# A change to a kernel

A Trainium2 kernel in raw Bass. Each change is traced through the code before it is run; then its result is given, and at the end why.

## The inputs

From the reference program:

~~~python
kernel_name = 'mk_adaln_d2_jaxref_r8_3477c4'
~~~

The reference program's inputs, by name, type and shape:

~~~text
L0_attn_x: float32 [8, 512, 128]
L0_attn_Wq: float32 [128, 128]
L0_attn_bq: float32 [128]
L0_attn_Wk: float32 [128, 128]
L0_attn_bk: float32 [128]
L0_attn_Wv: float32 [128, 128]
L0_attn_bv: float32 [128]
L0_attn_Wo: float32 [128, 128]
L0_attn_bo: float32 [128]
L0_attn_conv_w: float32 [8, 1, 3]
L0_attn_conv_b: float32 [8]
L0_ffn_g1: float32 [128]
L0_ffn_be1: float32 [128]
L0_ffn_mix_w: float32 [128, 128]
L0_ffn_mix_b: float32 [128]
L0_ffn_g2: float32 [128]
L0_ffn_be2: float32 [128]
L0_ffn_router_w: float32 [128, 8]
L0_ffn_w1: float32 [8, 128, 512]
L0_ffn_b1: float32 [8, 512]
L0_ffn_w2: float32 [8, 512, 128]
L0_ffn_b2: float32 [8, 128]
L0_c: float32 [8, 128]
L0_wmod: float32 [128, 768]
L1_attn_in_proj_w: float32 [512, 128]
L1_attn_conv_w: float32 [256, 1, 4]
L1_attn_conv_b: float32 [256]
L1_attn_x_proj_w: float32 [288, 256]
L1_attn_dt_proj_w: float32 [256, 256]
L1_attn_dt_proj_b: float32 [256]
L1_attn_A_log: float32 [256, 16]
L1_attn_D: float32 [256]
L1_attn_out_proj_w: float32 [128, 256]
L1_ffn_router_w: float32 [128, 8]
L1_ffn_router_b: float32 [8]
L1_ffn_w_c_fc: float32 [8, 128, 512]
L1_ffn_b_c_fc: float32 [8, 1, 512]
L1_ffn_w_gate: float32 [8, 128, 512]
L1_ffn_b_gate: float32 [8, 1, 512]
L1_ffn_w_c_proj: float32 [8, 512, 128]
L1_ffn_b_c_proj: float32 [8, 1, 128]
L1_c: float32 [8, 128]
L1_wmod: float32 [128, 768]
~~~

## The kernel

This version passes the check below. Parts that the changes do not touch are left out, as marked.

~~~python
from contextlib import ExitStack
import numpy as np
import concourse.bass as bass
from concourse import mybir
from concourse.alu_op_type import AluOpType as ALU
F32, BF16, F16, I32, U32 = mybir.dt.float32, mybir.dt.bfloat16, mybir.dt.float16, mybir.dt.int32, mybir.dt.uint32
ACT = mybir.ActivationFunctionType
AX = mybir.AxisListType
B, S, D = 8, 512, 128
P = 128
NT = S // P
HEADS, HD = 8, 16
TOPK = int(S * 0.2)
SCALE = 0.25 * 1.25
W_LO, W_HI = 25.0, 31.0
E, F = 8, 512
FC = F // P
DI, NS = 256, 16
DC = DI // P
CAP = int(1.2 * 2 * S // E)
SLOTS = E * CAP
CHUNKS = (SLOTS + P - 1) // P
PICKS = 2 * NT
LN_EPS = 1e-5
BIG = 1e30
Q_PART = (0, 0, 0, 1, 1, 1, 2, 2)
K_PART = (0, 1, 2, 0, 1, 2, 0, 1)
LOG1P = (0.99999999, -0.49999893, 0.3332971, -0.24951616, 0.19663274, -0.15269667, 0.10543624, -0.05637361,
         0.01954253, -0.00317606)
TILES = NT * HEADS
GROUPS = 4
GT = TILES // GROUPS
GUESS = 0.87
SIGNS = 3
SLOPE = 1.0 / 143.0
ROUNDS = 5
WIN_LO, WIN_HI = TOPK - 8, TOPK - 1
MIDDLE = (WIN_LO + WIN_HI) / 2.0
FULL = (TOPK + 7) // 8
class Signal:
    def __init__(self, sem, per, unit, lag, fresh):
        self.sem, self.per, self.unit, self.lag = sem, per, unit, lag
        self.when, self.fresh = [], fresh
    def up(self, ins):
        ins.then_inc(self.sem, self.unit)
        self.fresh.append(self)
        return ins
    def at(self, b, i=0):
        assert b * self.per + i >= 0
        return self.sem, (b * self.per + i + 1) * self.unit
    def known(self, value):
        n = value // self.unit
        return self.when[n - 1] if n <= len(self.when) else None
    def all(self, b):
        return self.at(b, self.per - 1)
class Own:
    def __init__(self, eng, sem):
        self.eng, self.sem, self.n = eng, sem, 0
    def up(self, ins):
        ins.then_inc(self.sem, 1)
        self.n += 1
        return self.n
    def settle(self):
        self.eng.wait_ge(self.sem, self.n)
def build_program(nc, A, out):
    with ExitStack() as ctx:
        emit(nc, ctx, A, out)
def emit(nc, ctx, A, out):
    sb = lambda name, shape, dt=F32: ctx.enter_context(nc.sbuf_tensor(name, shape, dt))
    ps = lambda name, shape, dt=F32: ctx.enter_context(nc.psum_tensor(name, shape, dt))
    pe, act, dve, pool, sp = nc.tensor, nc.scalar, nc.vector, nc.gpsimd, nc.sync
    sem = lambda name: ctx.enter_context(nc.semaphore("s_" + name))
    fresh, signals = [], {}
    def sig(name, per=1, unit=1, lag=None):
        one = Signal(sem(name), per, unit, lag or (0.1 if unit == 1 else 2.8), fresh)
        signals[one.sem.name] = one
        return one
    od, oa = Own(dve, sem("dve")), Own(act, sem("act"))
    s_rare = sem("rare")
    ident = sb("ident", [P, P]); ones_block = sb("ones_block", [P, P])
    onehot = sb("onehot", [3 * 32, 32, P], BF16)
    stacker = sb("stacker", [E, 3 * 32])
    fold = sb("fold", [P, 32])
    zero_bf = sb("zero_bf", [P, S], BF16)
    iota_rev = sb("iota_rev", [P, NT, E])
    halfs = sb("halfs", [P, NT])
    minus_big = sb("minus_big", [P, P], BF16)
    ones_col = sb("ones_col", [P, 1])
    upto = sb("upto", [P, P], BF16); ones_bf = sb("ones_bf", [P, P], BF16)
    base = sb("base", [P, PICKS, E]); spare = sb("spare", [P, PICKS], U32)
    slots = nc.dram_tensor("slots", (SLOTS + PICKS * P, D), F32, kind="Internal").ap()
    results = nc.dram_tensor("results", (CHUNKS * P, D), F32, kind="Internal").ap()
    places = sb("places", [P, 8 * FULL])
    EARLY = (("Wq", [P, P]), ("Wk", [P, P]), ("Wv", [P, P]), ("WoA", [P, P]), ("WoB", [P, P]), ("Wo", [P, P]),
             ("bq", [P, 1]), ("bk", [P, 1]), ("bv", [P, 1]), ("bo", [P, 1]), ("attn_cb", [P, 1]), ("attn_cw", [P, 3]),
             ("cT", [P, 2, B]), ("A_log", [P, DC, NS]))
    LATER = (("mix_w", [P, P]), ("g1", [P, 1]), ("be1", [P, 1]), ("g2", [P, 1]), ("be2", [P, 1]), ("mix_b", [P, 1]),
# ... lines 98 to 111 left out
    WF = [sb(f"WF_{s}", [P, F]) for s in range(2)]; WG = [sb(f"WG_{s}", [P, F]) for s in range(2)]
    WP = [sb(f"WP_{s}", [P, FC, D]) for s in range(2)]
# ... lines 114 to 116 left out
    def up_at(b, layer, e):
        return upw[e % 2].at(b, (e // 2, 4 + 2 * (e // 2) + 1)[layer])
    def down_at(b, layer, e):
        return downw[e % 2].at(b, 4 * layer + e // 2)
    def sp_up_weights(m):
        layer, e = m // E % 2, m % E
        if m >= 2 * E * B:
            return
        for t, name in (((W1, "w1"),), ((WF, "wfc"), (WG, "wgate")))[layer]:
            upw[e % 2].up(sp.dma_start(t[e % 2][:], A[name][e]))
    def sp_down_weights(m):
        layer, e = m // E % 2, m % E
        if m >= 2 * E * B:
            return
        downw[e % 2].up(sp.dma_start(WP[e % 2][:], A[("w2", "wproj")[layer]][e]))
    class Space:
        def __init__(self, name, norms):
            self.nrm = sb(name + "_nrm", [P, NT, D])
            self.stats = sb(name + "_stats", [P, NT, 6]); self.mv = sb(name + "_mv", [P, NT, 2])
            self.rstd = sb(name + "_rstd", [P, NT]); self.vpe = sb(name + "_vpe", [P, NT])
            self.hT = sb(name + "_hT", [P, S])
            self.c = [sb(f"{name}_c{i}", [P, S]) for i in range(3)]
            self.bank = [ps(f"ps_{name}{i}", [P, S]) for i in range(4)]
            self.norms = norms
            self.var, self.rooted = sig(name + "_var", norms), sig(name + "_rooted", norms)
            self.normal, self.turned = sig(name + "_normal", norms * NT), sig(name + "_turned", norms)
            self.normed = sig(name + "_normed", norms)
    att, rest = Space("att", 1), Space("rest", 5)
    in_tiles = lambda t: t[:].rearrange("p (a b) -> p a b", b=P)
    xr = [sb(f"xr{i}", [P, NT, D]) for i in range(3)]
    xin, sent = [sig(f"xin{i}", 1, 16) for i in range(3)], sig("sent", 1, 16)
    z16 = sb("z16", [P, 2 * GT, S], F16)
    wmod = z16[:].rearrange("p i t -> p (i t)").bitcast(F32)[:, 0:12 * P].rearrange("p (l n) -> p l n", l=2)
    QT = sb("QT", [P, S]); KT = sb("KT", [P, S])
    both_parts = sb("both_parts", [P, 2, 3, S], BF16)
    parts, parts2 = both_parts[:, 0], both_parts[:, 1]
    ctx_ = both_parts[:].rearrange("p a b t -> p (a b t)").bitcast(F32)[:, 0:2 * S].rearrange("p (a t) -> p a t", a=2)
    qk = sb("qk", [P, 2, HEADS, S], BF16)
    qs, ks = qk[:, 0], qk[:, 1]
    Vp = sb("Vp", [P, NT, HEADS, 32])
    Qpad = sb("Qpad", [P, NT, HEADS, 4, HD], BF16)
    gsum = sb("gsum", [P, S])
    wmask = sb("wmask", [P, TILES, S], BF16)
    zs = [z16[:].rearrange("p i t -> p (i t)").bitcast(F32)[:, n * S:(n + 1) * S] for n in range(6)]
    prob, tsc, pT = zs[0:2], zs[2:4], [t.rearrange("p (a b) -> p a b", b=P) for t in zs[4:6]]
    best = [sb(f"best{u}", [P, 8 * FULL]) for u in range(2)]; pick = sb("pick", [P, 8 * FULL])
    general = att.c[0]
    g_ = {n: sb("g_" + n, [P, TILES]) for n in ("t", "c", "tl", "cl", "th", "ch", "tn", "d", "r", "rank", "v", "bad", "tneg")}
    gi = {n: sb("gi_" + n, [P, TILES], I32) for n in ("over", "under")}
    flagf = sb("flagf", [1, GROUPS, GT + 1]); flag = sb("flag", [1, GROUPS, GT + 1], I32)
    km = sb("km", [P, 1]); gram = sb("gram", [P, P])
    pool_pad = sb("pool_pad", [P, S + 2])
    mx, nmx, rsum, rrec = (sb(n, [P, NT, HEADS]) for n in ("mx", "nmx", "rsum", "rrec"))
    rexp = sb("rexp", [P, HEADS, 32]); och = sb("och", [P, 2, P])
    k_ps, q_ps, v_ps, kt, qt = sig("k_ps"), sig("q_ps"), sig("v_ps"), sig("kt"), sig("qt")
    centred, kturned, krows, gram_ps, gramd = sig("centred"), sig("kturned"), sig("krows"), sig("gram_ps"), sig("gramd")
    qturned, gq_ps, qgq, len_ps, lens, roots = sig("qturned"), sig("gq_ps"), sig("qgq"), sig("len_ps"), sig("lens"), sig("roots")
    splitted, bounced, stacked = sig("splitted", 2), sig("bounced", 12, 16, 3.5), sig("stacked", 22, 16, 6.0)
    raw, zed = sig("raw", TILES), sig("zed", TILES)
    aim, signed, counted = sig("aim", 1 + GROUPS * (ROUNDS - 1)), sig("signed", GROUPS * (ROUNDS - 1) * SIGNS), sig("counted", GROUPS)
    tallied, ranked = sig("tallied", GROUPS), sig("ranked", GROUPS)
    below, masked, weighed, gathered = sig("below", TILES), sig("masked", TILES), sig("weighed", TILES), sig("gathered", TILES)
    summed, folded, keyed = sig("summed", GROUPS), sig("folded", GROUPS), sig("keyed", GROUPS)
    pooled, pool_ps, padded = sig("pooled"), sig("pool_ps"), sig("padded")
    scored, emph, expd = sig("scored", TILES), sig("emph", TILES), sig("expd", TILES)
    pturned, carried, mixed = sig("pturned", TILES), sig("carried", TILES), sig("mixed", TILES)
    shared, shareT, chosen, divided = sig("shared", NT), sig("shareT", NT), sig("chosen", NT), sig("divided", NT)
    proj_ps, projected, outT, attended = sig("proj_ps"), sig("projected"), sig("outT"), sig("attended")
# ... lines 185 to 189 left out
    CT = hfc[0][0:E]
# ... lines 191 to 209 left out
    spreadsB = nc.dram_tensor("spreads", (NS, S), F32, kind="Internal").ap()
# ... lines 211 to 241 left out
    def pool_setup():
        built.up(pool.memset(ident[:], 0.0)); pool.wait_ge(*built.at(0, 0))
        built.up(pool.affine_select(out=ident[:], in_=ident[:], compare_op=ALU.not_equal, fill=1.0, base=0,
                                    pattern=[[-1, P]], channel_multiplier=1))
        built.up(pool.memset(halfs[:], -0.5))
        built.up(pool.memset(ones_block[:], 1.0 / (S * W_LO))); pool.wait_ge(*built.at(0, 3))
        ob = ones_block[:].rearrange("p (g d) -> p g d", d=HD)
        built.up(pool.affine_select(out=ob, in_=ob, compare_op=ALU.is_ge, fill=0.0, base=0,
                                    pattern=[[-HD, HEADS], [0, HD]], channel_multiplier=1)); pool.wait_ge(*built.at(0, 4))
        built.up(pool.affine_select(out=ob, in_=ob, compare_op=ALU.is_ge, fill=0.0, base=HD - 1,
                                    pattern=[[HD, HEADS], [0, HD]], channel_multiplier=-1))
# ... lines 253 to 255 left out
        built.up(pool.affine_select(out=minus_big[:], in_=minus_big[:], compare_op=ALU.not_equal, fill=-BIG, base=0,
                                    pattern=[[-1, P]], channel_multiplier=1))
# ... lines 258 to 266 left out
        built.up(pool.affine_select(out=upto[:], in_=upto[:], compare_op=ALU.is_ge, fill=0.0, base=0,
                                    pattern=[[1, P]], channel_multiplier=-1))
        built.up(pool.iota(spare[:], pattern=[[P, PICKS]], base=SLOTS, channel_multiplier=1))
    def pool_one_hots():
        hot.up(pool.memset(onehot[:], 0.0)); pool.wait_ge(*hot.at(0, 0))
        hot.up(pool.memset(stacker[:], 0.0)); pool.wait_ge(*hot.at(0, 1))
        for a in range(3):
            hot.up(pool.affine_select(out=onehot[:], in_=onehot[:], compare_op=ALU.not_equal, fill=1.0, base=-32 * a,
                                      pattern=[[-1, 32], [0, P]], channel_multiplier=1)); pool.wait_ge(*hot.at(0, 2 + 2 * a))
            hot.up(pool.affine_select(out=stacker[:], in_=stacker[:], compare_op=ALU.not_equal, fill=1.0, base=32 * a,
                                      pattern=[[-1, 96]], channel_multiplier=1)); pool.wait_ge(*hot.at(0, 3 + 2 * a))
    def act_setup():
        act.wait_ge(*loaded.all(0))
        siluc.up(act.activation(wts["cT"][:], wts["cT"][:], ACT.Silu))
        siluc.up(act.activation(Aneg[:], wts["A_log"][:], ACT.Exp))
    def pe_setup():
        pe.wait_ge(*loaded.all(0))
        pe.wait_ge(*siluc.at(0, 0))
        for l in range(2):
            for j in range(6):
                mm = pe.matmul(att.bank[l][:, j * B:(j + 1) * B], wmod[:, l, j * P:(j + 1) * P], wts["cT"][:, l, :], start=True, stop=True)
            modp.up(mm)
        bop.up(pe.matmul(att.bank[3][:, 0:1], wts["Wo"][:], wts["bv"][:], start=True, stop=True))
# ... lines 290 to 316 left out
    def pe_late():
        turnedP.up(pe.transpose(rest.bank[0][:, 0:E], wts["bproj"][:], ident[0:E, 0:E]))
    def dve_late():
        gbs.up(dve.tensor_scalar(gbh[:], modT[1][:, :, 5], 0.5, None, ALU.mult))
        dve.wait_ge(*turnedP.at(0))
        gbs.up(dve.tensor_tensor(gbb[:], modT[1][:, :, 5:6].broadcast_to([P, B, E]),
                                 rest.bank[0][:, 0:E].rearrange("p (a e) -> p a e", a=1).broadcast_to([P, B, E]), ALU.mult))
    def started(eng):
        eng.wait_ge(*built.all(0))
        eng.wait_ge(*cleared.all(0))
        eng.wait_ge(*ready.all(0))
        eng.wait_ge(*loaded.all(0))
    def pe_norm(w, b, k):
        for j in range(NT):
            yield w.normal.at(b, k * NT + j)
            pe.wait_ge(*w.normal.at(b, k * NT + j))
            mm = pe.transpose(in_tiles(w.bank[0])[:, j, :], w.nrm[:, j, :], ident[:])
        w.turned.up(mm)
        yield 1.32
    def act_norm(w, b, k, scale, shift, dst):
        yield w.turned.at(b, k)
        act.wait_ge(*w.turned.at(b, k))
        w.normed.up(act.activation(dst[:], w.bank[0][:], ACT.Identity, bias=shift, scale=scale))
        yield 0.81
    def dve_norm(w, b, k, src):
        for j in range(NT):
            od.up(dve.bn_stats(w.stats[:, j, :], src[:, j, :]))
            yield 0.26
        od.settle()
# ... lines 346 to 348 left out
        od.settle()
        w.var.up(dve.tensor_scalar(w.vpe[:], w.mv[:, :, 1], LN_EPS, None, ALU.add))
        yield 0.21
        yield w.rooted.at(b, k)
        dve.wait_ge(*w.rooted.at(b, k))
        for j in range(NT):
            w.normal.up(dve.tensor_scalar(w.nrm[:, j, :], src[:, j, :], w.mv[:, j, 0:1], w.rstd[:, j:j + 1],
                                          ALU.subtract, ALU.mult))
            yield 0.36
    def pool_norm(w, b, k):
        yield w.var.at(b, k)
        pool.wait_ge(*w.var.at(b, k))
        w.rooted.up(pool.tensor_tensor(w.rstd[:], w.vpe[:], halfs[:], ALU.pow))
        yield 1.06
    def dve_split(src, dst, res, last):
        od.up(dve.tensor_copy(dst[:, 0, :], src)); od.settle()
        od.up(dve.tensor_tensor(res, src, dst[:, 0, :], ALU.subtract)); od.settle()
        od.up(dve.tensor_copy(dst[:, 1, :], res)); od.settle()
        last.up(dve.tensor_tensor(dst[:, 2, :], res, dst[:, 1, :], ALU.subtract))
    def sp_stack(b, half):
        yield splitted.at(b, half)
        sp.wait_ge(*splitted.at(b, half))
        if b or half:
            yield stacked.at(b, 11 * half - 1)
            sp.wait_ge(*stacked.at(b, 11 * half - 1))
        for n, src in ((0, parts), (1, parts2)):
            for a in range(3):
                bounced.up(sp.dma_start(A["bounce"][n, a].rearrange("d (h t) -> h d t", h=HEADS), src[:, a, :]))
                yield 0.45
        yield bounced.at(b, 6 * half + 5)
        sp.wait_ge(*bounced.at(b, 6 * half + 5))
        if half:
            yield below.all(b)
            sp.wait_ge(*below.all(b))
        elif b:
            yield scored.all(b - 1)
            sp.wait_ge(*scored.all(b - 1))
        for c in range(0, 8, 3):
            here = K_PART[c:c + 3]
            stacked.up(sp.dma_start(ks[c * HD:(c + len(here)) * HD].rearrange("p h t -> p (h t)"),
                                    A["bounce"][0, 0:len(here)].rearrange("a d x -> (a d) x")))
            yield 0.45
        for c, a in enumerate(Q_PART):
            stacked.up(sp.dma_start(qs[c * HD:(c + 1) * HD].rearrange("p h t -> p (h t)"), A["bounce"][1, a]))
            yield 0.45
    def pe_prepare(b):
        bk = att.bank
        yield from pe_norm(att, b, 0)
        yield att.normed.at(b)
        pe.wait_ge(*att.normed.at(b))
        k_ps.up(pe.matmul(bk[0][:], wts["Wk"][:], att.hT[:], start=True, stop=True))
        yield 1.09
        q_ps.up(pe.matmul(bk[1][:], wts["Wq"][:], att.hT[:], start=True, stop=True))
        yield 1.09
        for j in range(NT):
            mm = pe.matmul(bk[2][:, j * P:(j + 1) * P], att.hT[:, j * P:(j + 1) * P], wts["Wv"][:], start=True, stop=True)
        v_ps.up(mm)
        yield 1.32
        yield centred.at(b)
        pe.wait_ge(*centred.at(b))
        for j in range(NT):
            mm = pe.transpose(in_tiles(bk[0])[:, j, :], in_tiles(att.c[1])[:, j, :], ident[:])
        kturned.up(mm)
        yield 1.32
        yield krows.at(b)
        pe.wait_ge(*krows.at(b))
        for j in range(NT):
            mm = pe.matmul(bk[3][:, 0:P], att.nrm[:, j, :], att.nrm[:, j, :], start=j == 0, stop=j == NT - 1)
        gram_ps.up(mm)
        yield 1.32
        yield qt.at(b)
        pe.wait_ge(*qt.at(b))
        for j in range(NT):
            mm = pe.transpose(in_tiles(bk[0])[:, j, :], QT[:, j * P:(j + 1) * P], ident[:])
        qturned.up(mm)
        yield 1.32
        yield gramd.at(b)
        pe.wait_ge(*gramd.at(b))
        gq_ps.up(pe.matmul(bk[1][:], gram[:], QT[:], start=True, stop=True))
        yield 1.09
        yield qgq.at(b)
        pe.wait_ge(*qgq.at(b))
        len_ps.up(pe.matmul(bk[3][:], ones_block[:], att.c[0][:], start=True, stop=True))
        yield 1.09
        yield stacked.at(b, 10)
        pe.wait_ge(*stacked.at(b, 10))
    def act_prepare(b):
        bk, mod = att.bank, modT[0][:, b]
        yield from act_norm(att, b, 0, mod[:, 1:2], mod[:, 0:1], att.hT)
        yield k_ps.at(b)
        act.wait_ge(*k_ps.at(b))
        kt.up(act.activation(KT[:], bk[0][:], ACT.Identity, bias=wts["bk"][:]))
        yield 0.73
        yield q_ps.at(b)
        act.wait_ge(*q_ps.at(b))
        qt.up(act.activation(QT[:], bk[1][:], ACT.Identity, bias=wts["bq"][:], scale=SCALE))
        yield 0.73
        yield kturned.at(b)
        act.wait_ge(*kturned.at(b))
        krows.up(act.activation(att.nrm[:], in_tiles(bk[0]), ACT.Copy))
        yield 0.63
        yield lens.at(b)
        act.wait_ge(*lens.at(b))
        oa.up(act.activation(att.c[2][:], att.c[2][:], ACT.Ln)); oa.settle()
        yield 0.67
        roots.up(act.activation(att.c[2][:], att.c[2][:], ACT.Exp, scale=-0.5))
        yield 0.67
    def dve_prepare(b):
        bk, (c0, c1, c2) = att.bank, att.c
        yield xin[b % 3].at(b // 3)
        dve.wait_ge(*xin[b % 3].at(b // 3))
        yield from dve_norm(att, b, 0, xr[b % 3])
        yield kt.at(b)
# ... lines 462 to 465 left out
        yield 0.19
        centred.up(dve.tensor_scalar(c1[:], KT[:], km[:], None, ALU.add))
        yield 0.84
        yield centred.at(b)
        dve.wait_ge(*centred.at(b))
        if b:
            yield proj_ps.at(b - 1)
            dve.wait_ge(*proj_ps.at(b - 1))
        dve_split(c1[:], parts, c0[:], od)
        yield 1.75
        yield gram_ps.at(b)
        dve.wait_ge(*gram_ps.at(b))
        gramd.up(dve.tensor_tensor(gram[:], bk[3][:, 0:P], ones_block[:], ALU.mult))
        yield 0.33
        yield v_ps.at(b)
        dve.wait_ge(*v_ps.at(b))
        for j in range(NT):
            od.up(dve.tensor_copy(Vp[:, j, :, 0:HD], bk[2][:, j * P:(j + 1) * P].rearrange("p (h d) -> p h d", d=HD)))
            yield 0.26
        yield gq_ps.at(b)
        dve.wait_ge(*gq_ps.at(b))
        yield qt.at(b)
        dve.wait_ge(*qt.at(b))
        od.settle()
        qgq.up(dve.tensor_tensor(c0[:], bk[1][:], QT[:], ALU.mult))
        yield 0.73
        yield len_ps.at(b)
        dve.wait_ge(*len_ps.at(b))
        lens.up(dve.tensor_scalar(c2[:], bk[3][:], (S * W_LO) ** 2 / S, 2.0 ** -40, ALU.mult, ALU.max))
        yield 0.73
        yield qturned.at(b)
        dve.wait_ge(*qturned.at(b))
        qrow = bk[0][:].rearrange("p (j h d) -> p j h d", j=NT, d=HD)
        qres = c0[:].rearrange("p (j h d) -> p j h d", j=NT, d=HD)
        for j in range(NT):
            od.up(dve.tensor_copy(Qpad[:, j, :, 0], qrow[:, j]))
            yield 0.26
        od.settle()
        for j in range(NT):
            od.up(dve.tensor_tensor(qres[:, j], qrow[:, j], Qpad[:, j, :, 0], ALU.subtract))
            yield 0.26
        od.settle()
        for j in range(NT):
            od.up(dve.tensor_copy(Qpad[:, j, :, 1], qres[:, j]))
            yield 0.20
        od.settle()
        for j in range(NT):
            od.up(dve.tensor_tensor(Qpad[:, j, :, 2], qres[:, j], Qpad[:, j, :, 1], ALU.subtract))
            yield 0.27
        yield roots.at(b)
        dve.wait_ge(*roots.at(b))
        od.settle()
        od.up(dve.tensor_tensor(c2[:], QT[:], c2[:], ALU.mult)); od.settle()
        yield 0.73
        dve_split(c2[:], parts2, c0[:], splitted)
        yield 1.75
    def pe_raw(i, bank, stop):
        j, h = i % NT, i // NT
        return pe.matmul(bank[:], qs[:, h, j * P:(j + 1) * P], ks[:, h, :], start=True, stop=stop)
    def pe_refill(b, g):
        for i in range(g * GT, (g + 1) * GT):
            if i:
                yield zed.at(b, i - 1)
                pe.wait_ge(*zed.at(b, i - 1))
            raw.up(pe_raw(i, att.bank[0], True))
            yield 0.29
    def act_refill(b, g):
        if g >= 2:
            yield ranked.at(b, g - 2)
            act.wait_ge(*ranked.at(b, g - 2))
        for i in range(g * GT, (g + 1) * GT):
            yield raw.at(b, i)
            act.wait_ge(*raw.at(b, i))
            zed.up(act.activation(z16[:, i % (2 * GT), :], att.bank[0][:], ACT.Copy))
            yield 0.63
    def counts(k):
        return GT if k == ROUNDS - 1 else GT - SIGNS
    def act_search(b, g):
        for k in range(ROUNDS):
            for n in range(counts(k)):
                if k < ROUNDS - 1 and 0 < n <= SIGNS:
                    i = (g + 1) * GT - n
                    yield aim.at(b, 0 if k == 0 else 1 + g * (ROUNDS - 1) + k - 1)
                    act.wait_ge(*aim.at(b, 0 if k == 0 else 1 + g * (ROUNDS - 1) + k - 1))
                    yield zed.at(b, i)
                    act.wait_ge(*zed.at(b, i))
                    signed.up(act.activation(wmask[:, i, :], z16[:, i % (2 * GT), :], ACT.Sign, bias=g_["tneg"][:, i:i + 1],
                                             accum_out=g_["c"][:, i:i + 1]))
                    yield 0.94
    def dve_search(b, g):
        sl = slice(g * GT, (g + 1) * GT)
        v = {n: w[:, sl] for n, w in {**g_, **gi}.items()}
        for k in range(ROUNDS):
# ... lines 559 to 566 left out
            for n in range(counts(k)):
                i = g * GT + n
                if k == 0:
                    yield zed.at(b, i)
                    dve.wait_ge(*zed.at(b, i))
                od.up(dve.tensor_scalar(wmask[:, i, :], z16[:, i % (2 * GT), :], g_["t"][:, i:i + 1], None, ALU.is_ge, ALU.add,
                                        accum_out=g_["c"][:, i:i + 1]))
                yield 0.82
            if not last:
                yield signed.at(b, (g * (ROUNDS - 1) + k + 1) * SIGNS - 1)
                dve.wait_ge(*signed.at(b, (g * (ROUNDS - 1) + k + 1) * SIGNS - 1))
                od.settle()
                od.up(dve.tensor_scalar(v["c"][:, GT - SIGNS:GT], v["c"][:, GT - SIGNS:GT], float(S), 0.5, ALU.add, ALU.mult))
                yield 0.37
            od.settle()
# ... lines 582 to 672 left out
    def act_choice(b, g):
        yield gathered.at(b, (g + 1) * GT - 1)
        act.wait_ge(*gathered.at(b, (g + 1) * GT - 1))
        if g:
            yield folded.at(b, g - 1)
            act.wait_ge(*folded.at(b, g - 1))
        summed.up(act.activation(gsum[:], sums[:], ACT.Copy))
        yield 0.64
    def dve_rare(ins, n):
        ins.then_inc(s_rare, 1)
        dve.wait_ge(s_rare, n)
        return n + 1
    def dve_choice(b, g):
# ... lines 686 to 705 left out
        for i in range(lo, hi + 2):
# ... lines 707 to 711 left out
            if i < hi:
                u = i % 2
                yield below.at(b, i)
                dve.wait_ge(*below.at(b, i))
                if i - 2 in picked:
                    dve.wait_ge(od.sem, picked[i - 2])
# ... lines 718 to 742 left out
    def pool_choice(b, g):
        lo, hi = g * GT, (g + 1) * GT
        for i in range(lo, hi + 2):
            if lo <= i - 1 < hi:
                yield masked.at(b, i - 1)
                pool.wait_ge(*masked.at(b, i - 1))
                weighed.up(pool.tensor_scalar(wmask[:, i - 1, :], wmask[:, i - 1, :], W_HI - W_LO, W_LO, ALU.mult, ALU.add))
                yield 0.67
    def dve_guess(b):
        od.up(dve.memset(g_["t"][:], GUESS))
        for n, v in (("tl", -30.0), ("cl", float(S)), ("th", 30.0), ("ch", 0.0)):
            od.up(dve.memset(g_[n][:], v))
        aim.up(dve.memset(g_["tneg"][:], -GUESS))
        yield 0.7
    def pe_rescale(b):
        yield pooled.at(b)
        pe.wait_ge(*pooled.at(b))
        pool_ps.up(pe.matmul(att.bank[0][:], ones_block[:], att.c[0][:], start=True, stop=True))
        yield 1.09
    def act_rescale(b):
        yield pool_ps.at(b)
        act.wait_ge(*pool_ps.at(b))
        padded.up(act.activation(pool_pad[:, 1:S + 1], att.bank[0][:], ACT.Copy))
        yield 0.64
    def dve_rescale(b):
        c0, c1, c2 = att.c
        cw = wts["attn_cw"]
        for g in range(GROUPS):
            yield keyed.at(b, g)
            dve.wait_ge(*keyed.at(b, g))
        pooled.up(dve.tensor_copy(c0[:], c2[:]))
        yield 0.46
        yield bounced.at(b, 5)
        dve.wait_ge(*bounced.at(b, 5))
        dve_split(QT[:], parts2, c1[:], od)
        yield 1.75
        yield padded.at(b)
        dve.wait_ge(*padded.at(b))
        od.settle()
        od.up(dve.tensor_scalar(c0[:], pool_pad[:, 0:S], cw[:, 0:1], wts["attn_cb"][:], ALU.mult, ALU.add)); od.settle()
        yield 0.59
        od.up(dve.scalar_tensor_tensor(c1[:], pool_pad[:, 1:S + 1], cw[:, 1:2], c0[:], ALU.mult, ALU.add)); od.settle()
        yield 0.79
        od.up(dve.scalar_tensor_tensor(c2[:], pool_pad[:, 2:S + 2], cw[:, 2:3], c1[:], ALU.mult, ALU.add)); od.settle()
        yield 0.79
        od.up(dve.tensor_tensor(c1[:], KT[:], c2[:], ALU.mult)); od.settle()
        yield 0.73
        dve_split(c1[:], parts, c0[:], splitted)
        yield 1.75
    lbank, tbank, obank = att.bank[0:2], att.bank[2], att.bank[3]
    def pe_normalise(b, j):
        yield shared.at(b, j)
        pe.wait_ge(*shared.at(b, j))
        if j:
            yield chosen.at(b, j - 1)
            pe.wait_ge(*chosen.at(b, j - 1))
        for a in range(2):
            mm = pe.transpose(obank[:, (2 + a) * P:(3 + a) * P], rexp[:, 4 * a:4 * a + 4, :].rearrange("p h d -> p (h d)"), ident[:])
        shareT.up(mm)
        yield 0.66
    def pe_softmax(b):
        yield stacked.at(b, 21)
        pe.wait_ge(*stacked.at(b, 21))
        for i in range(TILES + 4):
            if i < TILES:
                j, h, u = i // HEADS, i % HEADS, i % 2
                if i >= 2:
                    yield emph.at(b, i - 2)
                    pe.wait_ge(*emph.at(b, i - 2))
                scored.up(pe.matmul(lbank[u][:], qs[:, h, j * P:(j + 1) * P], ks[:, h, :], start=True, stop=True))
                yield 0.29
            if 0 <= i - 3 < TILES:
                n = i - 3
                j, h, u = n // HEADS, n % HEADS, n % 2
                a, o = h // 4, 32 * (h % 4)
                yield carried.at(b, n)
                pe.wait_ge(*carried.at(b, n))
                if j:
                    yield divided.at(b, j - 1)
                    pe.wait_ge(*divided.at(b, j - 1))
                for kc in range(NT):
                    mm = pe.matmul(obank[o:o + 32, a * P:(a + 1) * P], Vp[:, kc, h, :], pT[u][:, kc, :], start=kc == 0, stop=kc == NT - 1)
                mixed.up(mm)
                yield 1.32
            if 0 <= i - 1 < TILES:
                n = i - 1
                yield expd.at(b, n)
                pe.wait_ge(*expd.at(b, n))
                if n:
                    yield carried.at(b, n - 1)
                    pe.wait_ge(*carried.at(b, n - 1))
                for kc in range(NT):
                    mm = pe.transpose(in_tiles(tbank)[:, kc, :], prob[n % 2][:, kc * P:(kc + 1) * P], ident[:])
                pturned.up(mm)
                yield 1.32
            if i >= 3 and (i - 3) % HEADS == HEADS - 1:
                yield from pe_normalise(b, (i - 3) // HEADS)
    def act_softmax(b):
        for i in range(TILES + 4):
            if 0 <= i - 1 < TILES:
                n = i - 1
                j, h, u = n // HEADS, n % HEADS, n % 2
                yield emph.at(b, n)
                act.wait_ge(*emph.at(b, n))
# ... lines 847 to 862 left out
    def dve_softmax(b):
        for i in range(TILES + 4):
            if i < TILES:
                j, h, u = i // HEADS, i % HEADS, i % 2
                yield scored.at(b, i)
                dve.wait_ge(*scored.at(b, i))
                if i >= 2:
                    yield expd.at(b, i - 2)
# ... lines 871 to 874 left out
            if i >= 3 and (i - 3) % HEADS == HEADS - 1:
                j = (i - 3) // HEADS
                yield expd.at(b, (j + 1) * HEADS - 1)
                dve.wait_ge(*expd.at(b, (j + 1) * HEADS - 1))
                if j:
                    yield shareT.at(b, j - 1)
# ... lines 881 to 891 left out
                yield mixed.at(b, (j + 1) * HEADS - 1)
                dve.wait_ge(*mixed.at(b, (j + 1) * HEADS - 1))
                divided.up(dve.tensor_tensor(ctx_[:, :, j * P:(j + 1) * P], obank[:, 0:2 * P].rearrange("p (a t) -> p a t", a=2),
                                             och[:], ALU.mult))
                yield 0.46
    def pe_project(b):
        bk = att.bank
# ... lines 899 to 910 left out
    def act_project(b):
        yield proj_ps.at(b)
        act.wait_ge(*proj_ps.at(b))
        projected.up(act.activation(att.c[0][:], att.bank[0][:], ACT.Identity, bias=gbo[:, b:b + 1], scale=modT[0][:, b, 2:3]))
        yield 0.82
    def dve_project(b):
        yield outT.at(b)
        dve.wait_ge(*outT.at(b))
        attended.up(dve.tensor_tensor(xr[b % 3][:], xr[b % 3][:], in_tiles(att.bank[1]), ALU.add))
        yield 0.72
    def pe_turn(src, bank):
        for j in range(NT):
            mm = pe.transpose(in_tiles(bank)[:, j, :], src[:, j, :], ident[:])
        return mm
    def pe_add(b, n):
        yield out0.at(b, n)
        pe.wait_ge(*out0.at(b, n))
        turned_back.up(pe_turn(in_tiles(rest.c[0]), rest.bank[1]))
        yield 1.25
    def dve_add(b, n):
        yield turned_back.at(b, 2 + n)
        dve.wait_ge(*turned_back.at(b, 2 + n))
        added.up(dve.tensor_tensor(xr[b % 3][:], xr[b % 3][:], in_tiles(rest.bank[1]), ALU.add))
        yield 0.72
    def dve_split_stacked(src, last):
        od.up(dve.tensor_copy(cpart[:], src)); od.settle()
        od.up(dve.tensor_tensor(cres[:], src, cpart[:], ALU.subtract)); od.settle()
        od.up(dve.tensor_copy(cmid[:], cres[:])); od.settle()
        od.up(dve.tensor_copy(cpart[32:64], cmid[32:64]))
        last.up(dve.tensor_tensor(cpart[64:96], cres[64:96], cmid[64:96], ALU.subtract))
    def pe_spread(e, bank):
        return pe.matmul(bank[:], onehot[:, e, :], cpart[:], start=True, stop=True)
    def pe_close(bank):
        return pe.matmul(bank[:], zero_bf[:, 0:P], zero_bf[:], start=False, stop=True)
    def bcast(v):
        return v[:].rearrange("p (j a) -> p j a", a=1).broadcast_to([P, NT, E])
    def dve_first_max(src, oh, vmax, scratch):
        od.up(dve.tensor_reduce(vmax[:], src[:], AX.X, ALU.max)); od.settle()
        od.up(dve.tensor_tensor(scratch[:], src[:], bcast(vmax), ALU.is_equal)); od.settle()
        od.up(dve.tensor_tensor(scratch[:], scratch[:], iota_rev[:], ALU.mult)); od.settle()
        od.up(dve.tensor_reduce(sv["m"][:], scratch[:], AX.X, ALU.max)); od.settle()
        od.up(dve.tensor_tensor(oh[:], scratch[:], bcast(sv["m"]), ALU.is_equal)); od.settle()
    def pe_router(name):
        for j in range(NT):
            mm = pe.matmul(rest.bank[2][:, j * E:(j + 1) * E], rest.hT[:, j * P:(j + 1) * P], wts[name][:], start=True, stop=True)
        return mm
    logits = rest.bank[2][:, 0:NT * E].rearrange("p (j e) -> p j e", e=E)
    def pe_mixture0(b):
        bk, (c0, c1, c2) = rest.bank, rest.c
# ... lines 960 to 990 left out
    def act_mixture0(b):
        c0, c1, c2 = rest.c
        mod = modT[0][:, b]
        yield from act_norm(rest, b, 0, mod[:, 4:5], mod[:, 3:4], c1)
        yield from act_norm(rest, b, 1, wts["g1"][:], wts["be1"][:], c0)
        yield from act_norm(rest, b, 2, wts["g2"][:], wts["be2"][:], rest.hT)
        yield expl.at(b, 0)
        act.wait_ge(*expl.at(b, 0))
        expld.up(act.activation(sm["p"][:], sm["t"][:], ACT.Exp))
        yield 0.27
    def dve_mixture0(b):
        bk, (c0, c1, c2) = rest.bank, rest.c
# ... lines 1003 to 1050 left out
        bk, n_all = rest.bank, E * FC
# ... lines 1052 to 1084 left out
        bk, n_all = rest.bank, E * FC
# ... lines 1086 to 1108 left out
    def dve_experts0(b):
        c0, c1, c2 = rest.c
        yield y0.at(b)
        dve.wait_ge(*y0.at(b))
        od.up(dve.tensor_tensor(c0[:], rest.bank[3][:], c2[:], ALU.add)); od.settle()
        yield 0.73
        out0.up(dve.tensor_scalar(c0[:], c0[:], modT[0][:, b, 5:6], None, ALU.mult))
        yield 0.53
        yield from dve_add(b, 0)
# ... lines 1118 to 1133 left out
        bk = rest.bank
# ... lines 1135 to 1169 left out
        bk = rest.bank
# ... lines 1171 to 1198 left out
        softe.up(act.activation(e, e, ACT.Exp, scale=-1.0))
        yield 1.10
    def dve_mamba(b):
        bk, c2 = rest.bank, rest.c[2]
# ... lines 1203 to 1243 left out
    def pool_mamba(b):
        yield from pool_norm(rest, b, 3)
        yield conved.at(b, DC - 1)
        pool.wait_ge(*conved.at(b, DC - 1))
        zeroed.up(pool.memset(rest.c[2][:], 0.0))
        yield 0.57
# ... lines 1250 to 1264 left out
        bk = rest.bank
# ... lines 1266 to 1292 left out
        bk = rest.bank
# ... lines 1294 to 1309 left out
        bk, (c0, c1, c2) = rest.bank, rest.c
# ... lines 1311 to 1376 left out
        bk = rest.bank
# ... lines 1378 to 1394 left out
        for n, bank in enumerate((bk[0], bk[1], bk[3])):
# ... lines 1396 to 1400 left out
        bk = rest.bank
# ... lines 1402 to 1407 left out
        for n, bank in enumerate((bk[0], bk[1], bk[3])):
# ... lines 1409 to 1414 left out
        bk = rest.bank
# ... lines 1416 to 1435 left out
        at = bk[1][:, 0:PICKS * E].rearrange("p (m e) -> p m e", e=E)
# ... lines 1437 to 1462 left out
    def pool_mixture1(b):
        yield from pool_norm(rest, b, 4)
        yield routed.at(b, 1)
        pool.wait_ge(*routed.at(b, 1))
        if b == 0:
            yield wiped.all(0)
            pool.wait_ge(*wiped.all(0))
        for m in range(PICKS):
            sent_in.up(pool.indirect_dma_start(slots, bass.IndirectOffsetOnAxis(ap=goes[:, m:m + 1], axis=0),
                                               rest.nrm[:, m % NT, :], None))
            yield 1.00
    def sp_mixture1(b):
        yield sent_in.all(b)
        sp.wait_ge(*sent_in.all(b))
        slotted.up(sp.dma_start(rowsS, slots[0:CHUNKS * P].rearrange("(c p) d -> p c d", p=P)))
        yield 0.45
    STEPS1 = E * FC + 9
    def pe_experts1(b):
        bk, n_all = rest.bank, E * FC
# ... lines 1482 to 1521 left out
        bk, n_all = rest.bank, E * FC
# ... lines 1523 to 1562 left out
        bk, n_all = rest.bank, E * FC
# ... lines 1564 to 1590 left out
    def pool_experts1(b):
        yield stored.at(b)
        pool.wait_ge(*stored.at(b))
        for m in range(PICKS):
            fetched.up(pool.indirect_dma_start(back[:, m, :], None, results, bass.IndirectOffsetOnAxis(ap=slot[:, m:m + 1], axis=0)))
            yield 1.00
    def sp_experts1(b):
        yield res_rows.all(b)
        sp.wait_ge(*res_rows.all(b))
        stored.up(sp.dma_start(results.rearrange("(c p) d -> p c d", p=P), rowsS))
        yield 0.45
        yield out1.all(b)
        sp.wait_ge(*out1.all(b))
        sent.up(sp.dma_start(out[b].rearrange("(j p) d -> p j d", p=P), xr[b % 3][:]))
        yield 0.45
    def sp_rows():
        for b in range(1, B):
            if b >= 3:
                yield sent.at(b - 3)
                sp.wait_ge(*sent.at(b - 3))
            xin[b % 3].up(sp.dma_start(xr[b % 3][:], A["x"][b].rearrange("(j p) d -> p j d", p=P)))
            yield 0.45
    def sp_ups():
        for m in range(2 * E * B - 2):
            b, layer, e = m // (2 * E), m // E % 2, m % E
            used = (up0, up1)[layer].at(b, FC * e + FC - 1)
            yield used
            sp.wait_ge(*used)
            sp_up_weights(m + 2)
            yield 0.9 if (m + 2) // E % 2 else 0.45
    def sp_downs():
        for m in range(2 * E * B - 2):
            b, layer, e = m // (2 * E), m // E % 2, m % E
            used = down1.at(b, e) if layer else down0.at(b, FC * e + FC - 1)
            yield used
            sp.wait_ge(*used)
            sp_down_weights(m + 2)
            yield 0.45
    every = range(B)
    def pe_attention():
        for b in every:
            yield from pe_prepare(b)
            yield from pe_rescale(b)
            yield from pe_softmax(b)
            yield from pe_project(b)
    def act_attention():
        for b in every:
            yield from act_prepare(b)
            for g in range(GROUPS):
                yield from act_search(b, g)
            yield from act_rescale(b)
            yield from act_softmax(b)
            yield from act_project(b)
    def dve_attention():
        for b in every:
            yield from dve_prepare(b)
            yield from dve_guess(b)
            for g in range(GROUPS):
                yield from dve_search(b, g)
            yield from dve_rescale(b)
            yield from dve_softmax(b)
            yield from dve_project(b)
    def pool_attention():
        for b in every:
            yield from pool_norm(att, b, 0)
    def sp_attention():
        for b in every:
            yield from sp_stack(b, 0)
            yield from sp_stack(b, 1)
    def pe_refills():
        for b in every:
            yield stacked.at(b, 10)
            pe.wait_ge(*stacked.at(b, 10))
            for g in range(GROUPS):
                yield from pe_refill(b, g)
    def act_refills():
        for b in every:
            for g in range(GROUPS):
                yield from act_refill(b, g)
    def pe_choices():
        for b in every:
            for g in range(GROUPS):
                yield from pe_choice(b, g)
    def act_choices():
        for b in every:
            for g in range(GROUPS):
                yield from act_choice(b, g)
    def dve_choices():
        for b in every:
            for g in range(GROUPS):
                yield from dve_choice(b, g)
    def pool_choices():
        for b in every:
            for g in range(GROUPS):
                yield from pool_choice(b, g)
# ... lines 1686 to 1699 left out
    def act_rest():
        yield late.all(0)
        act.wait_ge(*late.all(0))
        for b in every:
            yield from act_mixture0(b)
            yield from act_experts0(b)
            yield from act_mamba(b)
            yield from act_states(b)
            yield from act_mixture1(b)
            yield from act_experts1(b)
# ... lines 1710 to 1722 left out
    def pool_rest():
        pool_one_hots()
        yield 20.0
        for b in every:
            for k in range(3):
                yield from pool_norm(rest, b, k)
            yield from pool_experts0(b)
            yield from pool_mamba(b)
            yield from pool_states(b)
            yield from pool_mixture1(b)
            yield from pool_experts1(b)
    def sp_rest():
        for b in every:
            yield from sp_mamba(b)
            yield from sp_mixture1(b)
            yield from sp_experts1(b)
# ... lines 1739 to 1745 left out
        heads = {t: 0.0 for t in range(len(threads))}
# ... lines 1747 to 1777 left out
    NEAR = 0.3
# ... lines 1779 to 1785 left out
          (("sp", sp_rows()), ("sp", sp_ups()), ("sp", sp_downs())))
    sp.wait_ge(*sent.at(B - 1))
def kernel(**inputs):
# ... lines 1789 to 1822 left out
    aps = {k: nc.dram_tensor("in_" + k, v.shape, mybir.dt.from_np(v.dtype), kind="ExternalInput").ap() for k, v in data.items()}
    aps["bounce"] = nc.dram_tensor("bounce", (2, 3, HD, HEADS * S), BF16, kind="Internal").ap()
    out = nc.dram_tensor("out", (B, S, D), F32, kind="ExternalOutput").ap()
# ... lines 1826 to 1829 left out
~~~

## The check

Each version is built for the chip and then run in the instruction-level simulator with its race detector on. The run must end, and the outputs must be finite and agree with the reference within bounds. A version can fail by a data race, a semaphore race, a deadlock, NaN or inf, wrong values, a read of memory that it has not written, or a refusal by the build. The simulator fills memory that was never written with NaN and refuses most reads of bytes that still belong to an earlier tile.

## Change 1, to the kernel above

~~~diff
--- before.py
+++ after.py
@@ -83,7 +83,7 @@
     fold = sb("fold", [P, 32])
     zero_bf = sb("zero_bf", [P, S], BF16)
     iota_rev = sb("iota_rev", [P, NT, E])
-    halfs = sb("halfs", [P, NT])
+    halfs = sb("halfs", [P, TILES])
     minus_big = sb("minus_big", [P, P], BF16)
     ones_col = sb("ones_col", [P, 1])
     upto = sb("upto", [P, P], BF16); ones_bf = sb("ones_bf", [P, P], BF16)
@@ -164,6 +164,7 @@
     g_ = {n: sb("g_" + n, [P, TILES]) for n in ("t", "c", "tl", "cl", "th", "ch", "tn", "d", "r", "rank", "v", "bad", "tneg")}
     gi = {n: sb("gi_" + n, [P, TILES], I32) for n in ("over", "under")}
     flagf = sb("flagf", [1, GROUPS, GT + 1]); flag = sb("flag", [1, GROUPS, GT + 1], I32)
+    row_ms, row_scale = sb("row_ms", [P, TILES]), sb("row_scale", [P, TILES])
     km = sb("km", [P, 1]); gram = sb("gram", [P, P])
     pool_pad = sb("pool_pad", [P, S + 2])
     mx, nmx, rsum, rrec = (sb(n, [P, NT, HEADS]) for n in ("mx", "nmx", "rsum", "rrec"))
@@ -171,7 +172,8 @@
     k_ps, q_ps, v_ps, kt, qt = sig("k_ps"), sig("q_ps"), sig("v_ps"), sig("kt"), sig("qt")
     centred, kturned, krows, gram_ps, gramd = sig("centred"), sig("kturned"), sig("krows"), sig("gram_ps"), sig("gramd")
     qturned, gq_ps, qgq, len_ps, lens, roots = sig("qturned"), sig("gq_ps"), sig("qgq"), sig("len_ps"), sig("lens"), sig("roots")
-    splitted, bounced, stacked = sig("splitted", 2), sig("bounced", 12, 16, 3.5), sig("stacked", 22, 16, 6.0)
+    splitted, bounced, stacked = sig("splitted", 3), sig("bounced", 9, 16, 3.5), sig("stacked", 14, 16, 6.0)
+    qread = sig("qread", NT)
     raw, zed = sig("raw", TILES), sig("zed", TILES)
     aim, signed, counted = sig("aim", 1 + GROUPS * (ROUNDS - 1)), sig("signed", GROUPS * (ROUNDS - 1) * SIGNS), sig("counted", GROUPS)
     tallied, ranked = sig("tallied", GROUPS), sig("ranked", GROUPS)
@@ -358,39 +360,48 @@
     def pool_norm(w, b, k):
         yield w.var.at(b, k)
         pool.wait_ge(*w.var.at(b, k))
-        w.rooted.up(pool.tensor_tensor(w.rstd[:], w.vpe[:], halfs[:], ALU.pow))
+        w.rooted.up(pool.tensor_tensor(w.rstd[:], w.vpe[:], halfs[:, 0:NT], ALU.pow))
         yield 1.06
     def dve_split(src, dst, res, last):
         od.up(dve.tensor_copy(dst[:, 0, :], src)); od.settle()
         od.up(dve.tensor_tensor(res, src, dst[:, 0, :], ALU.subtract)); od.settle()
         od.up(dve.tensor_copy(dst[:, 1, :], res)); od.settle()
         last.up(dve.tensor_tensor(dst[:, 2, :], res, dst[:, 1, :], ALU.subtract))
-    def sp_stack(b, half):
-        yield splitted.at(b, half)
-        sp.wait_ge(*splitted.at(b, half))
-        if b or half:
-            yield stacked.at(b, 11 * half - 1)
-            sp.wait_ge(*stacked.at(b, 11 * half - 1))
-        for n, src in ((0, parts), (1, parts2)):
-            for a in range(3):
-                bounced.up(sp.dma_start(A["bounce"][n, a].rearrange("d (h t) -> h d t", h=HEADS), src[:, a, :]))
-                yield 0.45
-        yield bounced.at(b, 6 * half + 5)
-        sp.wait_ge(*bounced.at(b, 6 * half + 5))
-        if half:
-            yield below.all(b)
-            sp.wait_ge(*below.all(b))
-        elif b:
-            yield scored.all(b - 1)
-            sp.wait_ge(*scored.all(b - 1))
+    def sp_bounce(b, n, src, k):
+        yield splitted.at(b, k)
+        sp.wait_ge(*splitted.at(b, k))
+        for a in range(3):
+            bounced.up(sp.dma_start(A["bounce"][n, a].rearrange("d (h t) -> h d t", h=HEADS), src[:, a, :]))
+            yield 0.45
+    def sp_stack_k():
         for c in range(0, 8, 3):
             here = K_PART[c:c + 3]
             stacked.up(sp.dma_start(ks[c * HD:(c + len(here)) * HD].rearrange("p h t -> p (h t)"),
                                     A["bounce"][0, 0:len(here)].rearrange("a d x -> (a d) x")))
             yield 0.45
+    def sp_stack(b):
+        if b:
+            yield stacked.all(b - 1)
+            sp.wait_ge(*stacked.all(b - 1))
+        yield from sp_bounce(b, 0, parts, 0)
+        yield from sp_bounce(b, 1, parts2, 1)
+        yield bounced.at(b, 5)
+        sp.wait_ge(*bounced.at(b, 5))
+        if b:
+            yield scored.all(b - 1)
+            sp.wait_ge(*scored.all(b - 1))
+        yield from sp_stack_k()
         for c, a in enumerate(Q_PART):
             stacked.up(sp.dma_start(qs[c * HD:(c + 1) * HD].rearrange("p h t -> p (h t)"), A["bounce"][1, a]))
             yield 0.45
+        yield stacked.at(b, 10)
+        sp.wait_ge(*stacked.at(b, 10))
+        yield from sp_bounce(b, 0, parts, 2)
+        yield bounced.at(b, 8)
+        sp.wait_ge(*bounced.at(b, 8))
+        yield below.all(b)
+        sp.wait_ge(*below.all(b))
+        yield from sp_stack_k()
     def pe_prepare(b):
         bk = att.bank
         yield from pe_norm(att, b, 0)
@@ -428,8 +439,12 @@
         yield 1.09
         yield qgq.at(b)
         pe.wait_ge(*qgq.at(b))
-        len_ps.up(pe.matmul(bk[3][:], ones_block[:], att.c[0][:], start=True, stop=True))
-        yield 1.09
+        heads = ones_block[:].rearrange("p (g d) -> p g d", d=HD)[:, :, 0]
+        for j in range(NT):
+            mm = pe.matmul(bk[3][:, 0:TILES].rearrange("p (h j) -> p h j", j=NT)[:, :, j], att.c[0][:, j * P:(j + 1) * P], heads,
+                           start=True, stop=True)
+        len_ps.up(mm)
+        yield 0.60
         yield stacked.at(b, 10)
         pe.wait_ge(*stacked.at(b, 10))
     def act_prepare(b):
@@ -447,12 +462,12 @@
         act.wait_ge(*kturned.at(b))
         krows.up(act.activation(att.nrm[:], in_tiles(bk[0]), ACT.Copy))
         yield 0.63
+    def pool_prepare(b):
+        yield from pool_norm(att, b, 0)
         yield lens.at(b)
-        act.wait_ge(*lens.at(b))
-        oa.up(act.activation(att.c[2][:], att.c[2][:], ACT.Ln)); oa.settle()
-        yield 0.67
-        roots.up(act.activation(att.c[2][:], att.c[2][:], ACT.Exp, scale=-0.5))
-        yield 0.67
+        pool.wait_ge(*lens.at(b))
+        roots.up(pool.tensor_tensor(row_scale[:], row_ms[:], halfs[:], ALU.pow))
+        yield 1.20
     def dve_prepare(b):
         bk, (c0, c1, c2) = att.bank, att.c
         yield xin[b % 3].at(b // 3)
@@ -471,8 +486,12 @@
         if b:
             yield proj_ps.at(b - 1)
             dve.wait_ge(*proj_ps.at(b - 1))
-        dve_split(c1[:], parts, c0[:], od)
-        yield 1.75
+        dve_split(c1[:], parts, c0[:], splitted)
+        yield 2.34
+        yield qt.at(b)
+        dve.wait_ge(*qt.at(b))
+        dve_split(QT[:], parts2, c2[:], splitted)
+        yield 2.34
         yield gram_ps.at(b)
         dve.wait_ge(*gram_ps.at(b))
         gramd.up(dve.tensor_tensor(gram[:], bk[3][:, 0:P], ones_block[:], ALU.mult))
@@ -484,15 +503,13 @@
             yield 0.26
         yield gq_ps.at(b)
         dve.wait_ge(*gq_ps.at(b))
-        yield qt.at(b)
-        dve.wait_ge(*qt.at(b))
         od.settle()
         qgq.up(dve.tensor_tensor(c0[:], bk[1][:], QT[:], ALU.mult))
         yield 0.73
         yield len_ps.at(b)
         dve.wait_ge(*len_ps.at(b))
-        lens.up(dve.tensor_scalar(c2[:], bk[3][:], (S * W_LO) ** 2 / S, 2.0 ** -40, ALU.mult, ALU.max))
-        yield 0.73
+        lens.up(dve.tensor_scalar(row_ms[:], bk[3][:, 0:TILES], (S * W_LO) ** 2 / S, 2.0 ** -40, ALU.mult, ALU.max))
+        yield 0.25
         yield qturned.at(b)
         dve.wait_ge(*qturned.at(b))
         qrow = bk[0][:].rearrange("p (j h d) -> p j h d", j=NT, d=HD)
@@ -502,8 +519,10 @@
             yield 0.26
         od.settle()
         for j in range(NT):
-            od.up(dve.tensor_tensor(qres[:, j], qrow[:, j], Qpad[:, j, :, 0], ALU.subtract))
+            qread.up(dve.tensor_tensor(qres[:, j], qrow[:, j], Qpad[:, j, :, 0], ALU.subtract))
             yield 0.26
+        yield qread.all(b)
+        dve.wait_ge(*qread.all(b))
         od.settle()
         for j in range(NT):
             od.up(dve.tensor_copy(Qpad[:, j, :, 1], qres[:, j]))
@@ -512,13 +531,6 @@
         for j in range(NT):
             od.up(dve.tensor_tensor(Qpad[:, j, :, 2], qres[:, j], Qpad[:, j, :, 1], ALU.subtract))
             yield 0.27
-        yield roots.at(b)
-        dve.wait_ge(*roots.at(b))
-        od.settle()
-        od.up(dve.tensor_tensor(c2[:], QT[:], c2[:], ALU.mult)); od.settle()
-        yield 0.73
-        dve_split(c2[:], parts2, c0[:], splitted)
-        yield 1.75
     def pe_raw(i, bank, stop):
         j, h = i % NT, i // NT
         return pe.matmul(bank[:], qs[:, h, j * P:(j + 1) * P], ks[:, h, :], start=True, stop=stop)
@@ -530,13 +542,15 @@
             raw.up(pe_raw(i, att.bank[0], True))
             yield 0.29
     def act_refill(b, g):
+        yield roots.at(b)
+        act.wait_ge(*roots.at(b))
         if g >= 2:
             yield ranked.at(b, g - 2)
             act.wait_ge(*ranked.at(b, g - 2))
         for i in range(g * GT, (g + 1) * GT):
             yield raw.at(b, i)
             act.wait_ge(*raw.at(b, i))
-            zed.up(act.activation(z16[:, i % (2 * GT), :], att.bank[0][:], ACT.Copy))
+            zed.up(act.activation(z16[:, i % (2 * GT), :], att.bank[0][:], ACT.Copy, scale=row_scale[:, i:i + 1]))
             yield 0.63
     def counts(k):
         return GT if k == ROUNDS - 1 else GT - SIGNS
@@ -774,8 +788,6 @@
         yield 0.46
         yield bounced.at(b, 5)
         dve.wait_ge(*bounced.at(b, 5))
-        dve_split(QT[:], parts2, c1[:], od)
-        yield 1.75
         yield padded.at(b)
         dve.wait_ge(*padded.at(b))
         od.settle()
@@ -788,7 +800,7 @@
         od.up(dve.tensor_tensor(c1[:], KT[:], c2[:], ALU.mult)); od.settle()
         yield 0.73
         dve_split(c1[:], parts, c0[:], splitted)
-        yield 1.75
+        yield 2.34
     lbank, tbank, obank = att.bank[0:2], att.bank[2], att.bank[3]
     def pe_normalise(b, j):
         yield shared.at(b, j)
@@ -801,8 +813,8 @@
         shareT.up(mm)
         yield 0.66
     def pe_softmax(b):
-        yield stacked.at(b, 21)
-        pe.wait_ge(*stacked.at(b, 21))
+        yield stacked.at(b, 13)
+        pe.wait_ge(*stacked.at(b, 13))
         for i in range(TILES + 4):
             if i < TILES:
                 j, h, u = i // HEADS, i % HEADS, i % 2
@@ -1652,15 +1664,16 @@
             yield from dve_project(b)
     def pool_attention():
         for b in every:
-            yield from pool_norm(att, b, 0)
+            yield from pool_prepare(b)
     def sp_attention():
         for b in every:
-            yield from sp_stack(b, 0)
-            yield from sp_stack(b, 1)
+            yield from sp_stack(b)
     def pe_refills():
         for b in every:
             yield stacked.at(b, 10)
             pe.wait_ge(*stacked.at(b, 10))
+            yield qread.all(b)
+            pe.wait_ge(*qread.all(b))
             for g in range(GROUPS):
                 yield from pe_refill(b, g)
     def act_refills():
~~~

### Trace

1. The hunks in order.
 - `halfs` widens from [P, 4] to [P, 32].
 - `row_ms` and `row_scale` are new, [P, 32] F32 each.
 - `splitted` goes 2 to 3, `bounced` 12 to 9, `stacked` 22 to 14; `qread` is new with 4.
 - `pool_norm` slices `halfs`.
 - `sp_stack` is rewritten: bounce K and Q, stack both, bounce K again, restack K.
 - The length matmul becomes four, into `bk[3][:, 0:TILES]`.
 - Ln and Exp leave ACT; `pool_prepare` does the power.
 - `dve_prepare` signals the K split, splits `QT` with residue `c2`, writes `row_ms`, signals `qread`, and drops the scaled-Q split.
 - `act_refill` waits `roots` and scales by `row_scale[:, i:i + 1]`.
 - `dve_rescale` drops its Q split.
 - `pe_softmax` waits `stacked.at(b, 13)`; `pe_refills` waits `qread`.

2. Counts. Per batch `splitted` rises at the K split (0), the Q split (1) and in `dve_rescale` (2), making 3. `bounced` rises 3 + 3 + 3 = 9. `stacked` rises 3 (c = 0, 3, 6) + 8 + 3 = 14, so index 10 ends the first round and 13 the second. For b = 0, `stacked.at(0, 10)` is 176 and `.at(0, 13)` is 224; for b = 7 the last is (98 + 14) * 16 = 1792. `qread` rises four times, matching NT. The constants agree.

3. Can a shared DMA count be met by the wrong transfer? `bounced.at(b, 5)` needs six completions, and the seventh DMA waits `splitted.at(b, 2)`, which DVE raises after its own `bounced.at(b, 5)`. `stacked` entries 11 to 13 are issued after SP waits `stacked.at(b, 10)` and `below.all(b)`, by which time PE has passed its waits at 10. Next-batch entries follow `scored.all(b - 1)`, so PE has passed 13. The waits see only the full count, as the Trainium skill's page "DMA: Bandwidth & Descriptors" requires of a DMA semaphore.

4. DRAM `bounce` and the stacks. The second K bounce overwrites `bounce[0]`, read by stack DMAs 0 to 2; `stacked.at(b, 10)` precedes it. At batch b + 1, `stacked.all(b - 1)` opens `sp_stack`. `ks` is rewritten after `below.all(b)`; `qs` keeps unscaled Q for both rounds, which is what the removed split of `QT` supplied to the softmax.

5. `both_parts`: `ctx_` covers bytes 0 to 4095 per partition, so it overlaps `parts` (0 to 3071) and the first 1024 bytes of `parts2`. Is the early `parts2` write safe against `ctx_` of b - 1? The `proj_ps.at(b - 1)` wait stands before both splits. Rewriting `parts` in `dve_rescale` stands after `bounced.at(b, 5)`. Writing `ctx_` follows `mixed`, which follows `stacked.at(b, 13)`, which follows `bounced.at(b, 8)`. All are ordered.

6. The length matmuls. `att.c[0][:, j*P:(j+1)*P]` is [128 d, 128 tokens]; `heads` takes column 16g of `ones_block`, nonzero only for d in head g. The output is [128 tokens, 8], at columns h * 4 + j: j = 0 gives 0, 4, ..., 28; j = 3 gives 3, ..., 31. `pe_raw` uses `j, h = i % NT, i // NT`, so i = h * 4 + j. The indices match, and partition is the query token in both. Each `start=True` clears the bank's bits; does that lose earlier columns? The Trainium skill's PSUM page says bits are cleared and data is kept, and nothing accumulates afterwards. Columns are disjoint, so all 32 survive.

7. Arithmetic: Gram carries 1/(S W_LO), heads another, and `(S * W_LO) ** 2 / S` cancels both, leaving the row mean square, floored at 2^-40. Pool raises it to -0.5 over all 32 columns; `halfs` is wholly memset to -0.5. A positive factor per row applied to raw scores equals scaling Q beforehand. `pe_choice` and most of `dve_choice` are left out, so how they combine raw scores with `z16` cannot be read; an order inside a row does not change under a positive factor.

8. Operand legality: `row_ms` and `row_scale` are SBUF for Pool; DVE alone reads the PSUM lengths. A [128, 1] scale pointer on ACTIVATE is an allowed form by the Trainium skill's page on activation tables. Whether the builder restricts it for Copy cannot be read here. Added space is 112 + 256 bytes per partition, small.

9. Bank 0: the old `stacked.at(b, 10)` implied that DVE had finished `qrow`; the new one is earlier. Could `raw` for i = 0 overwrite `qrow`? `pe_refills` waits `qread.all(b)`, raised by the last readers of `qrow`, and an `od.settle()` covers the copies before. That closes it.

10. Bank 3 and `row_scale`: `lens` to Pool, `roots` to ACT, `zed` to DVE puts the length read before any later DVE signal. `row_scale` of b + 1 is written after `lens(b + 1)`, long after DVE has waited every `zed(b)`. `row_ms` likewise. `roots` is waited before every refill group, so no unwritten scale is read.

11. Among the removed waits are the `roots` wait on DVE and its settle. Qpad's last writes (slot 2) are od increments; later `od.settle()` lines in `dve_search` cover them before the signals that lead to the choice stage. `qt` moved earlier; it depends on `q_ps` alone, so DVE waiting there before `gramd` makes no cycle with PE, which awaits only `centred`, `krows` and `qt` up to the Gram product.

12. DVE neighbours: the K split's last op now raises `splitted`, not od, and reads `c0`; `qgq` later writes `c0`. Is it ordered? Between them lie the Q split's three settles and the Vp copies' settle, all counting od increments issued later on DVE, which the Trainium skill describes as a strict FIFO with the next operation held until the pipe empties. A read before a write on that engine is thus past. `c2` as residue: its next printed reader is the `pooled` copy, after `keyed`; SP and PE pass `splitted`, `stacked`, `raw`, `zed` first. `qres` reads wait `qread.all(b)` explicitly. `c0` becomes `qres` only after `len_ps`, so PE has read it.

13. Weighing: every new semaphore count, overlap and index closes. The riskiest new access is PE's early write of bank 0, closed by `pe.wait_ge(*qread.all(b))`; next is the `c0` rewrite of step 12, and then the scale operand with Copy. The forecast is a pass, with residual doubt over the hidden choice lines.

Verdict before the run: it passes the check (chance of passing: 77 in 100).

### Result

The version passed the check.

## Why change 1 passed

A near version failed with a data race:

~~~text
PsumBankConflict: PSUM bank conflict (core 0): PE WRITE(ps_att0) and the earlier DVE READ(ps_att0) both use PSUM bank 0, partitions 0-31, and nothing orders them: the earlier instruction is DVE instruction #190 and engine PE is only synchronized with DVE instructions through #179.
Prior Instruction I-495 : DVE TensorTensor out=[dt.float32@att_c0_set+384:[[512, 128], [1, 128]]] in=[dt.float32@ps_att0_set+384:[[512, 128], [1, 128]], dt.bfloat16@Qpad_set+1536:[[2048, 128], [64, 8], [1, 16]]] op=AluOpType.subtract  update:S[s_dve]++1
[cut]
~~~

From that version to this one:

~~~diff
--- before.py
+++ after.py
@@ -174,4 +174,5 @@
     qturned, gq_ps, qgq, len_ps, lens, roots = sig("qturned"), sig("gq_ps"), sig("qgq"), sig("len_ps"), sig("lens"), sig("roots")
     splitted, bounced, stacked = sig("splitted", 3), sig("bounced", 9, 16, 3.5), sig("stacked", 14, 16, 6.0)
+    qread = sig("qread", NT)
     raw, zed = sig("raw", TILES), sig("zed", TILES)
     aim, signed, counted = sig("aim", 1 + GROUPS * (ROUNDS - 1)), sig("signed", GROUPS * (ROUNDS - 1) * SIGNS), sig("counted", GROUPS)
@@ -519,6 +520,8 @@
         od.settle()
         for j in range(NT):
-            od.up(dve.tensor_tensor(qres[:, j], qrow[:, j], Qpad[:, j, :, 0], ALU.subtract))
+            qread.up(dve.tensor_tensor(qres[:, j], qrow[:, j], Qpad[:, j, :, 0], ALU.subtract))
             yield 0.26
+        yield qread.all(b)
+        dve.wait_ge(*qread.all(b))
         od.settle()
         for j in range(NT):
@@ -1670,4 +1673,6 @@
             yield stacked.at(b, 10)
             pe.wait_ge(*stacked.at(b, 10))
+            yield qread.all(b)
+            pe.wait_ge(*qread.all(b))
             for g in range(GROUPS):
                 yield from pe_refill(b, g)
~~~

The fragile place is PSUM bank 0. `pe_prepare` transposes `QT` into `bk[0]`, and `dve_prepare` reads it as `qrow` in the copies to `Qpad` slot 0 and the four subtractions into `qres`. `pe_refill` then overwrites `att.bank[0]` with raw scores.

Before the change, `stacked.at(b, 10)` covered those reads: the Q stack waited for the scaled-Q split, which DVE issued after them. Now Q is split earlier, so `stacked.at(b, 10)` can be reached while DVE still reads `qrow`.

The lines that keep it right are `qread.up(...)` on the four subtractions and `pe.wait_ge(*qread.all(b))` in `pe_refills`. The `od.settle()` before the subtractions brings the copies under the same wait.

The near version lacks them, and its subtractions raise only `od`. Its message names a DVE subtract reading `ps_att0_set+384`, which is the j = 3 subtraction, and a PE write to `ps_att0`, likely the first raw matmul. PE was synchronized with DVE only through #179, while the read is #190. The rule, from the message and the Trainium skill's PSUM page, is that two engines' accesses to one bank and quadrant must be ordered.

The trace in hindsight. The forecast was right. Step 9 decided it: it asked whether "`raw` for i = 0" could overwrite `qrow` and closed it with `pe.wait_ge(*qread.all(b))`, the line whose absence failed the near version.

Step 12 holds: the last K-split op raises `splitted`, so none of those settles counts it, but they count od increments issued after it on DVE, as the step says.

Three details in the trace are wrong, without effect on the verdict. Step 4 slips in an index: at batch b + 1 `sp_stack` opens with `stacked.all(b)`. Step 10 says that DVE "has waited every `zed(b)`", but in the printed lines DVE has no `zed` wait for the last three tiles of the last group; they reach it through `signed`, for one. Step 11 lists `qt` among what PE awaits "up to the Gram product", but `pe_prepare` waits `qt` after `gram_ps`.

Step 7 rested on the left-out `pe_choice` and `dve_choice`, and step 8 left the builder's view of the Copy scale open. The pass settles both for the simulator; a chip was not run.

To carry over. When a producer is moved earlier, list what its old completion signal also implied, and check that each PSUM bank's last reader still signals the next writer on another engine.
